# A change to a kernel

A Trainium2 kernel in Tile for eight cores. Each change is traced through the code before it is run; then its result is given, and at the end why.

## The inputs

From the reference program:

~~~python
kernel_name = 'mk_decoder_preln_d1_seqx_r4_8493af'
~~~

The reference program's inputs, by name, type and shape, before any split over the cores:

~~~text
x: bfloat16 [4, 512, 512]
ctx_1024: bfloat16 [4, 512, 256]
L0_attn_w_q: bfloat16 [512, 512]
L0_attn_w_k: bfloat16 [512, 512]
L0_attn_w_v: bfloat16 [512, 512]
L0_attn_w_o: bfloat16 [512, 512]
L0_xattn_in_proj_w: bfloat16 [512, 256]
L0_xattn_conv_w: bfloat16 [512, 4]
L0_xattn_conv_b: bfloat16 [512]
L0_xattn_x_proj_w: bfloat16 [48, 512]
L0_xattn_dt_proj_w: bfloat16 [512, 16]
L0_xattn_dt_proj_b: bfloat16 [512]
L0_xattn_A_log: bfloat16 [512, 16]
L0_xattn_D: bfloat16 [512]
L0_ffn_router_w: bfloat16 [8, 512]
L0_ffn_w_gate: bfloat16 [8, 352, 512]
L0_ffn_w_up: bfloat16 [8, 352, 512]
L0_ffn_w_down: bfloat16 [8, 512, 352]
~~~

## The kernel

This version passes the check below. Parts that the changes do not touch are left out, as marked.

~~~python
import numpy as np
import ml_dtypes
import concourse.bass as bass
from concourse import mybir
from concourse.libnrt import PhysicalAddress, get_dma_mask_from_physical, logical_to_physical_core_id
F32 = mybir.dt.float32
BF = mybir.dt.bfloat16
ACT = mybir.ActivationFunctionType
OP = mybir.AluOpType
AX = mybir.AxisListType
MAGIC = 12582912.0
NEG = -1e30
ALL = ("core_a", "core_b", "hbm")
def input_shard_spec():
    b = ("core_a", "core_b")
    return {
        "x": (b, None, None),
        "ctx_1024": (b, None, None),
        "L0_ffn_w_gate": (ALL, None, None),
        "L0_ffn_w_up": (ALL, None, None),
        "L0_ffn_w_down": (ALL, None, None),
    }
C_ID, C_M, C_OWN, C_OTH, C_BLK, C_TRI, C_IOT, C_W = 0, 128, 384, 1408, 1664, 1668, 1796, 1924
DENSE = 2
CAP = 64
def _route(arm, rank):
    phys = logical_to_physical_core_id(arm.logical - arm.logical % 8 + rank, arm.node_id_4)
    pa = PhysicalAddress.from_phys(phys)
    return pa.pnc, pa.rid, get_dma_mask_from_physical(arm.pa.phys, phys)
# ... lines 30 to 47 left out
def kernel(tc, ins, outs):
    nc = tc.nc
    V, S, T, G, Q = nc.vector, nc.scalar, nc.tensor, nc.gpsimd, nc.sync
# ... lines 51 to 58 left out
    with contextlib.ExitStack() as st:
        sb = st.enter_context(tc.tile_pool(name="sb", bufs=1))
        wk = st.enter_context(tc.tile_pool(name="wk", bufs=2))
        mm = st.enter_context(tc.tile_pool(name="mm", bufs=3, space=bass.MemoryType.PSUM))
        db = st.enter_context(tc.tile_pool(name="db", bufs=2, space=bass.MemoryType.PSUM))
        ya = st.enter_context(tc.tile_pool(name="ya", bufs=1, space=bass.MemoryType.PSUM))
        def ps(shape=(128, 512), dt=F32):
            return mm.tile(list(shape), dt, name="mmt", tag="mm")
        def fs(shape=(128, 512), dt=F32):
            return db.tile(list(shape), dt, name="pf", tag="db")
        def fy(a, shape=(128, 512), dt=F32):
            return ya.tile(list(shape), dt, name="pfy", tag=f"y{a % 2}")
        cst = sb.tile([128, C_W], BF, name="cst")
        ID = cst[:, C_ID:C_ID + 128]
        MSK = cst[:, C_M:C_M + 256]
        ones_f = sb.tile([128, 128], F32, name="ones_f")
        G.memset(ones_f[:], 1.0)
        def after(a, b, sync=False):
            kind = mybir.DependencyClass.Sync if sync else mybir.DependencyClass.NoSync
            tc.add_manual_dep(a.ins, b.ins.name, mybir.DependencyInfo(kind, mybir.DependencyReason.DATA), reason="order")
        cx = sb.tile([128, 4, 256], BF, name="cx", tag="cxt")
        S.dma_start(out=cx[:], in_=ctx[0].rearrange("(a p) d -> p a d", p=128))
        S.dma_start(out=cst[:, 0:128], in_=table[0, :, 0:128])
        wown = sb.tile([128, 2, 512], BF, name="wown", tag="wown")
# ... lines 83 to 85 left out
        ip = sb.tile([128, 2, 2, 256], BF, name="ip", tag="ipt")
# ... lines 87 to 89 left out
        cw = sb.tile([128, 2, 2, 4], BF, name="cw")
# ... lines 91 to 93 left out
        xs = sb.tile([128, 2, 2, 512], BF, name="xs")
# ... lines 95 to 97 left out
        vec = sb.tile([128, 8], BF, name="vec")
        def vload(col, name, k):
            v = ins[name][:].rearrange("(j k p) -> p j k", j=2, k=2)
            with nc.allow_non_contiguous_dma("small vectors"):
                Q.dma_start(out=vec[:, col:col + 2], in_=v[:, :, bass.ds(k, 1)].rearrange("p j k -> p (j k)"))
# ... lines 103 to 106 left out
        xp = sb.tile([48, 2, 2, 128], BF, name="xp")
# ... lines 108 to 110 left out
        dtw = sb.tile([128, 2, 16], BF, name="dtw")
        Q.dma_start(out=dtw[:], in_=ins["L0_xattn_dt_proj_w"][:, :].rearrange("(j k p) d -> p j k d", j=2, k=2)[:, :, bass.ds(hb_s, 1), :])
        al = sb.tile([128, 2, 16], BF, name="al")
        Q.dma_start(out=al[:], in_=ins["L0_xattn_A_log"][:, :].rearrange("(j k p) d -> p j k d", j=2, k=2)[:, :, bass.ds(hb_s, 1), :])
        Q.dma_start(out=cst[:, 128:C_W], in_=table[bass.ds(hb_s, 1), :, 128:C_W].rearrange("a p w -> p (a w)"))
        wg = sb.tile([128, 3, 512], BF, name="wg", tag="wgt")
        wu = sb.tile([128, 3, 512], BF, name="wu", tag="wut")
# ... lines 118 to 120 left out
        wd = sb.tile([128, 4, 352], BF, name="wd", tag="wdt")
        Q.dma_start(out=wd[:], in_=ins["L0_ffn_w_down"][0].rearrange("(a p) i -> p a i", p=128))
        rw = sb.tile([8, 512], BF, name="rw")
        Q.dma_start(out=rw[:], in_=ins["L0_ffn_router_w"][:, :])
        wab_all = sb.tile([128, 8, 2], F32, name="wab_all")
        wt_all = sb.tile([128, 8, 1024], BF, name="wt_all")
        ex_all = nc.dram_tensor("ex_all", [8, 128, 4352], BF)
        grec = [sb.tile([128, 256], BF, name=f"grec{i}") for i in range(2)]
# ... lines 129 to 132 left out
        wabs = sb.tile([128, 2], F32, name="wabs")
        wsum = sb.tile([128, 4], F32, name="wsum")
        G.memset(wsum[:], 0.0)
        wm = sb.tile([128, 4], F32, name="wm")
        thr = sb.tile([128, 4], F32, name="thr")
        tq = sb.tile([128, 2, 512], BF, name="tq", tag="tqx")
        wT = sb.tile([128, 2, 4, 128], BF, name="wT")
        vecf = sb.tile([128, 8], F32, name="vecf")
        ctxT = sb.tile([128, 2, 512], BF, name="ctxT", tag="cth")
        ipT = sb.tile([128, 2, 4, 128], BF, name="ipT", tag="iph")
        xz = sb.tile([128, 4, 515], BF, name="xz", tag="xz")
        G.memset(xz[:, :, 0:3], 0.0)
        u = sb.tile([128, 4, 512], BF, name="u", tag="ux1")
        xpT = sb.tile([128, 4, 48], BF, name="xpT")
        dtT = sb.tile([16, 2, 128], BF, name="dtT")
        xd = sb.tile([48, 512], BF, name="xd")
        cs = nc.dram_tensor("c_scratch", [16, 512], BF)
        Cb = sb.tile([128, 16, 512], BF, name="Cb", tag="big16")
        Bt = sb.tile([128, 4, 16], BF, name="Bt")
        du = sb.tile([128, 2, 512], BF, name="du", tag="dut")
        duT = sb.tile([128, 4, 2, 128], BF, name="duT")
        A = sb.tile([128, 2, 16], F32, name="A")
        st6 = sb.tile([128, 4, 6], F32, name="st6")
        mv = sb.tile([128, 4, 2], F32, name="mv")
        xc = sb.tile([128, 4, 512], F32, name="xc", tag="f8")
        amax = sb.tile([128, 4], F32, name="amax")
        rstd = sb.tile([128, 4], F32, name="rstd")
        esc = sb.tile([128, 1], F32, name="esc")
        lim = sb.tile([1, 1], F32, name="lim")
        fb = sb.tile([128, 1], F32, name="fb")
        dgD = sb.tile([128, 2, 128], BF, name="dgD")
        dgc = wk.tile([128, 4, 4, 128], BF, name="dgc", tag="pT")
        dgcs = [dgc[:, a, :, :] for a in range(4)]
        def rsqrt(dst, var_ap, n, nm):
            t = sb.tile([128, n], F32, name=nm + "_t")
            e = sb.tile([128, n], F32, name=nm + "_e")
            G.memset(e[:], -0.5)
            V.tensor_scalar(out=t[:], in0=var_ap, scalar1=1e-5, scalar2=None, op0=OP.add)
            G.tensor_tensor(out=dst, in0=t[:], in1=e[:], op=OP.pow)
        def weight_mean():
            for m in range(2):
                pr = slice(64 * m, 64 * m + 64)
                V.tensor_reduce(out=wsum[pr, m:4:2], in_=wab_all[pr].rearrange("p r i -> p i r"), axis=AX.X, op=OP.add)
            pw = ps()
            T.matmul(pw[:, 0:4], lhsT=ones_f[:], rhs=wsum[:], start=True, stop=True)
            V.tensor_copy(vecf[:], vec[:])
            V.tensor_scalar(out=wm[:], in0=pw[:, 0:4], scalar1=1.0 / 262144.0, scalar2=1e-5, op0=OP.mult, op1=OP.max)
            for m in range(2):
                sl = slice(64 * m, 64 * m + 64)
                V.tensor_scalar(out=thr[sl, 0:2], in0=wm[sl, m:4:2], scalar1=0.5, scalar2=None, op0=OP.mult)
            V.tensor_scalar(out=thr[:, 2:4], in0=thr[:, 0:2], scalar1=-1.0, scalar2=None, op0=OP.mult)
        def ternary(i):
            pos = wk.tile([128, 512], BF, name="pos", tag="pos")
            V.tensor_scalar(out=pos[:], in0=wown[:, i, :], scalar1=thr[:, i:i + 1], scalar2=None, op0=OP.is_gt)
            V.scalar_tensor_tensor(out=tq[:, i, :], in0=wown[:, i, :], scalar=thr[:, 2 + i:3 + i], in1=pos[:], op0=OP.is_lt, op1=OP.subtract)
        def ternary_t(i):
            pt = ps((128, 512), BF)
            for eb in range(4):
                T.transpose(pt[:, eb * 128:(eb + 1) * 128], tq[:, i, eb * 128:(eb + 1) * 128], ID)
            return S.copy(out=wT[:, i, :, :].rearrange("p b c -> p (b c)"), in_=pt[:])
        ID_f = sb.tile([128, 128], F32, name="ID_f")
        warm = sb.tile([128, 1], F32, name="warm")
        def table_load(func):
            S.activation(out=warm[:], in_=ones_f[:, 0:1], func=func)
        def proj_in(a):
            p = fs()
            for d in range(2):
                T.matmul(p[:], lhsT=ipT[:, d, a, :], rhs=ctxT[:, d, :], start=d == 0, stop=d == 1)
            S.copy(out=xz[:, a, 3:515], in_=p[:])
        def conv_w(a):
            with tc.high_priority():
                G.tensor_tensor(out=dgcs[a], in0=ID.unsqueeze(1).to_broadcast([128, 4, 128]), in1=cw[:, a // 2, a % 2, :].unsqueeze(2).to_broadcast([128, 4, 128]), op=OP.mult)
        def conv(a):
            p = fy(a)
            for jj in range(4):
                T.matmul(p[:], lhsT=dgcs[a][:, jj, :], rhs=xz[:, a, jj:jj + 512], start=jj == 0, stop=jj == 3)
            cbc = (a // 2) + 2 * (a % 2)
            S.activation(out=u[:, a, :], in_=p[:], func=ACT.Silu, bias=vecf[:, cbc:cbc + 1])
        def ln(s):
            xin = xs[:, s // 2, s % 2, :]
            V.bn_stats(out=st6[:, s, :], in_=xin)
        def ln_mean(s):
            V.bn_aggr(out=mv[:, s, :], in_=st6[:, s, :])
        def ln_center(s):
            V.tensor_scalar(out=xc[:, s, :], in0=xs[:, s // 2, s % 2, :], scalar1=mv[:, s, 0:1], scalar2=None, op0=OP.subtract)
        def ln_peak(s):
            V.tensor_reduce(out=amax[:, s:s + 1], in_=xc[:, s, :], axis=AX.X, op=OP.max, apply_absolute_value=True)
        exT = sb.tile([128, 4352], BF, name="exT", tag="e9")
# ... lines 221 to 224 left out
        rT = sb.tile([128, 4, 8], BF, name="rT")
        def expert_t(lo, hi):
            for c in range(lo, hi):
                pool_, tag = (ya, "av") if c < 2 else (ya, f"y{c % 2}") if c < 4 else (mm, "mm") if c < 7 else (ya, "av") if c % 2 else (mm, "mm")
                if c == 11:
                    p = pool_.tile([128, 4, 8], BF, name="pe", tag=tag)
# ... lines 231 to 233 left out
                elif c < 8:
                    src, dst, hb = (wg, gT, c) if c < 4 else (wu, uT, c - 4)
                    p = pool_.tile([128, 352], BF, name="pe", tag=tag)
# ... lines 237 to 240 left out
                else:
                    ib = c - 8
                    n = 128 if ib < 2 else 96
                    p = pool_.tile([128, 512], BF, name="pe", tag=tag)
# ... lines 245 to 247 left out
        ENG = mybir.EngineType
        with tc.manual_schedule(engines={ENG.DVE, ENG.Activation, ENG.PE}):
# ... lines 250 to 284 left out
            conv(2)
            p = fs((128, 4, 48), BF)
            for a in range(4):
                T.transpose(p[:, a, :], xp[:, a // 2, a % 2, :], ID[0:48, 0:48])
            S.copy(out=xpT[:], in_=p[:])
            p = fs((16, 2, 128), BF)
            for j in range(2):
                T.transpose(p[:, j, :], dtw[:, j, :], ID)
            S.copy(out=dtT[:], in_=p[:])
            expert_t(0, 1)
            conv(3)
# ... lines 296 to 310 left out
            for j in range(2):
                G.tensor_scalar(out=dgD[:, j, :], in0=ID, scalar1=vecf[:, 6 + j:7 + j], scalar2=1.0, op0=OP.mult, op1=OP.mult)
            p = fs((48, 512))
            for a in range(4):
                T.matmul(p[:], lhsT=xpT[:, a, :], rhs=u[:, a, :], start=a == 0, stop=a == 3)
            S.copy(out=xd[:], in_=p[:])
            Q.dma_start(out=cs[:, :], in_=xd[32:48, :])
            cb_dma = []
            for lo, hi in ((0, 3), (3, 16)):
                cb_dma.append(Q.dma_start(out=Cb[:, lo:hi, :].rearrange("p n l -> p (n l)"), in_=cs[lo:hi, :].rearrange("n l -> (n l)").partition_broadcast(128)))
            after(cb_dma[1], wt_last, sync=True)
            expert_t(1, 2)
            pd = [fs() for _ in range(2)]
            for j in range(2):
                T.matmul(pd[j][:], lhsT=dtT[:, j, :], rhs=xd[0:16, :], start=True, stop=True)
            delta = sb.tile([128, 2, 512], F32, name="delta", tag="xz")
# ... lines 327 to 330 left out
            pB = ya.tile([128, 4, 16], F32, name="pB", tag="av")
            for tb in range(4):
                for a in range(4):
                    T.matmul(pB[:, tb, :], lhsT=u[:, a, tb * 128:(tb + 1) * 128], rhs=xpT[:, a, 16:32], start=a == 0, stop=a == 3)
            S.copy(out=Bt[:], in_=pB[:])
            expert_t(2, 7)
            G.tensor_copy(ID_f[:], ID)
            G.tensor_copy(fb[:], MSK[:, 128:129])
        wtv = wt_all[:].rearrange("p r (i e m c) -> p r i e m c", i=2, e=4, m=2)
        def WT(m, eb):
            return wtv[:, :, m // 2, eb, m % 2, :]
        def WQK(m, eb, ob):
            return wqk[:, m, eb, 2 * ob:2 * ob + 2, :].rearrange("p r c -> p (r c)")
        IDb4 = ID.unsqueeze(1).to_broadcast([128, 4, 128])
        negm = sb.tile([128, 2, 16], BF, name="negm")
        qz = sb.tile([128, 4, 2, 4, 128], BF, name="qz", tag="q9")
        G.memset(qz[:].rearrange("p a b c d -> p (a b c d)"), 0.0)
        xqk = sb.tile([128, 4352], BF, name="xqk", tag="x9")
        kT = xqk[:, 2048:4096].rearrange("p (a b) -> p a b", a=4)
        va = sb.tile([128, 4, 16, 33], BF, name="va", tag="vat")
        G.memset(va[:, :, :, 32:33].rearrange("p a b c -> p (a b c)"), 1.0)
        sq = sb.tile([128, 4, 6, 128], BF, name="sq", tag="sq")
        qT = sb.tile([128, 4, 2, 128], BF, name="qT", tag="qon")
        am = sb.tile([128, 4], F32, name="am")
        sc = sb.tile([128, 4], F32, name="sc")
        isx = sb.tile([128, 4], F32, name="isx")
        xq = kT
        xqT = xqk[:, 0:2048].rearrange("p (a b c) -> p a b c", a=4, b=4)
        wqk = sb.tile([128, 2, 4, 8, 64], BF, name="wqk", tag="w9")
        BLK = cst[:, C_BLK:C_BLK + 4]
        nm = sb.tile([128, 2], BF, name="nm")
        bd = sb.tile([1, 2], F32, name="bd")
        flag = sb.tile([1, 1], mybir.dt.int32, name="flag")
        st2 = sb.tile([128, 2, 6], F32, name="st2")
        mv2 = sb.tile([128, 2, 2], F32, name="mv2")
        rs2 = sb.tile([128, 2], F32, name="rs2")
        nb2 = sb.tile([128, 2], F32, name="nb2")
        gx = sb.tile([128, 4, 512], F32, name="gx", tag="f8")
        gate, x2 = gx[:, 0:2, :], gx[:, 2:4, :]
        yps = [ya.tile([128, 512], F32, name=f"y{j}", tag=f"y{j}") for j in range(2)]
        dgBs, dAs, pbs, hs, hcs = {}, {}, {}, {}, {}
        tmp, ont = {}, {}
        def inputs(j):
            V.tensor_tensor(out=du[:, j, :], in0=delta[:, j, :], in1=u[:, 2 * j, :], op=OP.mult)
            p = fs((128, 4, 128), BF)
            for tb in range(4):
                T.transpose(p[:, tb, :], du[:, j, tb * 128:(tb + 1) * 128], ID)
            S.copy(out=duT[:, :, j, :], in_=p[:])
        def decay(k):
            n, j = k // 2, k % 2
            dAs[k] = wk.tile([128, 512], F32, name="dA", tag="dA", bufs=6)
            S.activation(out=dAs[k][:], in_=delta[:, j, :], func=ACT.Exp, scale=A[:, j, n:n + 1])
        def diag_b(n):
            dgBs[n] = wk.tile([128, 4, 128], BF, name="dgB", tag="dgB")
            G.tensor_tensor(out=dgBs[n][:], in0=IDb4, in1=Bt[:, :, n:n + 1].to_broadcast([128, 4, 128]), op=OP.mult)
        def drive(k):
            n, j = k // 2, k % 2
            pbs[k] = db.tile([128, 512], F32, name="pb", tag="db")
            for tb in range(4):
                T.matmul(pbs[k][:, tb * 128:(tb + 1) * 128], lhsT=duT[:, tb, j, :], rhs=dgBs[n][:, tb, :], start=True, stop=True)
        def run(k):
            hs[k] = wk.tile([128, 512], BF, name="h", tag="h", bufs=5)
            V.tensor_tensor_scan(out=hs[k][:], data0=dAs.pop(k)[:], data1=pbs.pop(k)[:], initial=0.0, op0=OP.mult, op1=OP.add)
        ON_V = (0, 2, 4, 6, 7, 8, 9, 14, 20, 26, 30, 31)
        def contract(k):
            hcs[k] = wk.tile([128, 512], BF, name="hc", tag="hc", bufs=4)
            (V if k in ON_V else G).tensor_tensor(out=hcs[k][:], in0=hs.pop(k)[:], in1=Cb[:, k // 2, :], op=OP.mult)
        def accumulate(k):
            T.matmul(yps[k % 2][:], lhsT=ID, rhs=hcs.pop(k)[:], start=False, stop=k // 2 == 15)
        def quant_x(s):
            t = wk.tile([128, 512], F32, name="qt", tag="qt")
            V.tensor_scalar(out=t[:], in0=xc[:, s, :], scalar1=sc[:, s:s + 1], scalar2=MAGIC, op0=OP.mult, op1=OP.add)
            V.tensor_scalar(out=xq[:, s, :], in0=t[:], scalar1=MAGIC, scalar2=isx[:, s:s + 1], op0=OP.subtract, op1=OP.mult)
            p = ps((128, 4, 128), BF)
            for eb in range(4):
                T.transpose(p[:, eb, :], xq[:, s, eb * 128:(eb + 1) * 128], ID)
            S.copy(out=xqT[:, :, s, :], in_=p[:])
        def proj_q(ob):
            p = ps((128, 2, 128))
            for eb in range(4):
                T.matmul(p[:], lhsT=WQK(0, eb, ob), rhs=xqT[:, eb, 0:4:2, :], start=eb == 0, stop=eb == 3)
            S.copy(out=qT[:, ob, :, :], in_=p[:])
            S.activation(out=sq[:, ob, 0:2, :], in_=p[:], func=ACT.Square)
        def spread_q(ob):
            for h in range(4):
                pr = slice(32 * h, 32 * h + 32)
                V.tensor_copy(qz[pr, ob, :, h, :], qT[pr, ob, :, :])
        def proj_k(ob):
            p = ps()
            for eb in range(4):
                T.matmul(p[:], lhsT=WQK(1, eb, ob), rhs=xqT[:, eb, :, :], start=eb == 0, stop=eb == 3)
            S.copy(out=kT[:, ob, :], in_=p[:])
            if ob == 3:
                S.activation(out=sq[:, ob, 2:6, :].rearrange("p a b -> p (a b)"), in_=p[:], func=ACT.Square)
            else:
                G.tensor_tensor(out=sq[:, ob, 2:6, :].rearrange("p a b -> p (a b)"), in0=kT[:, ob, :], in1=kT[:, ob, :], op=OP.mult)
        def proj_v(s):
            p = ps()
            for eb in range(4):
                T.matmul(p[:], lhsT=xqT[:, eb, s, :], rhs=WT(2, eb), start=eb == 0, stop=eb == 3)
            S.copy(out=va[:, s, :, 0:32], in_=p[:].rearrange("p (h d) -> p h d", d=32))
        def norms():
            p = tmp["pn"] = ps((128, 32, 4))
            for ob in range(4):
                for t in range(8):
                    T.matmul(p[:, 16 * (t // 4) + 4 * ob + t % 4, :], lhsT=sq[:, ob, t % 2 if t < 4 else t - 2, :], rhs=BLK, start=True, stop=True)
        def norm_max():
            V.tensor_reduce(out=nm[:], in_=tmp["pn"][:].rearrange("p (g a) b -> p g (a b)", g=2), axis=AX.X, op=OP.max)
        def norm_row():
            p = tmp["pr"] = ps((1, 2, 128))
            for a in range(2):
                T.matmul(p[:, a, :], lhsT=nm[:, a:a + 1], rhs=ID, start=True, stop=True)
        def scales():
            V.scalar_tensor_tensor(out=esc[:], in0=wm[:, 0:1], scalar=float(1.0 / np.sqrt(32.0).astype(np.float32)), in1=wm[:, 1:2], op0=OP.mult, op1=OP.mult)
            V.tensor_tensor(out=lim[:], in0=esc[0:1, :], in1=esc[0:1, :], op=OP.mult)
            V.reciprocal(out=lim[:], in_=lim[:])
            V.tensor_scalar(out=lim[:], in0=lim[:], scalar1=3600.0, scalar2=None, op0=OP.mult)
        def bound():
            V.tensor_reduce(out=bd[:], in_=tmp["pr"][:], axis=AX.X, op=OP.max)
            V.scalar_tensor_tensor(out=flag[:], in0=bd[:, 0:1], scalar=bd[:, 1:2], in1=lim[:], op0=OP.mult, op1=OP.is_ge)
        def maxima():
            rv = nc.values_load(flag[0:1, 0:1], engines=(ENG.PE, ENG.DVE), min_val=0, max_val=1)
            with tc.If(rv > 0):
                for j in range(2):
                    if j == 0:
                        for h2 in range(8):
                            p = ps((128, 2, 256))
                            T.matmul(p[:], lhsT=ID, rhs=MSK.unsqueeze(1).to_broadcast([128, 2, 256]), start=True, stop=False, skip_group_check=True)
                            for q in range(2):
                                h = 2 * h2 + q
                                T.matmul(p[:, q, :], lhsT=qz[:, h // 4, 0, h % 4, :], rhs=kT[:, h // 4, 0:256], start=False, stop=q == 1, skip_group_check=True)
                            V.tensor_reduce(out=negm[:, 0, 2 * h2:2 * h2 + 2], in_=p[:], axis=AX.X, op=OP.max, negate=True)
                    else:
                        for h in range(16):
                            p = ps()
                            T.matmul(p[:], lhsT=qz[:, h // 4, 1, h % 4, :], rhs=kT[:, h // 4, :], start=True, stop=False, skip_group_check=True)
                            T.matmul(p[:, 256:512], lhsT=ID, rhs=MSK, start=False, stop=True, skip_group_check=True)
                            V.tensor_reduce(out=negm[:, 1, h:h + 1], in_=p[:], axis=AX.X, op=OP.max, negate=True)
        def score(j, ob, kb):
            nkb = 2 + 2 * j
            if kb == 0:
                tmp["pT", j, ob] = wk.tile([128, 4, 4, 128], BF, name="pT", tag="pT")
            p = ps((128, 4, 128))
            msk = kb - (nkb - 2)
            T.matmul(p[:], lhsT=kT[:, ob, kb * 128:(kb + 1) * 128], rhs=qz[:, ob, j, :, :], start=True, stop=False, skip_group_check=True)
            if msk == 0:
                T.matmul(p[:], lhsT=MSK[:, 0:128], rhs=IDb4, start=False, stop=False, skip_group_check=True)
            for h4 in range(4):
                T.matmul(p[:, h4, :], lhsT=negm[:, j, 4 * ob + h4:4 * ob + h4 + 1].to_broadcast([128, 128]), rhs=ID, start=False, stop=h4 == 3, skip_group_check=True)
            bias = dict(bias=fb[:]) if msk == 1 else {}
            S.activation(out=tmp["pT", j, ob][:, kb, :, :], in_=p[:], func=ACT.Exp, scale=esc[:], **bias)
        def mix(j, ob):
            nkb = 2 + 2 * j
            half, o2 = ob // 2, ob % 2
            if o2 == 0:
                tmp["av"] = ya.tile([128, 8, 33], F32, name="av", tag="av")
            pT = tmp.pop(("pT", j, ob))
            for h4 in range(4):
                for kb in range(nkb):
                    T.matmul(tmp["av"][:, o2 * 4 + h4, :], lhsT=pT[:, kb, h4, :], rhs=va[:, kb, ob * 4 + h4, :], start=kb == 0, stop=kb == nkb - 1)
            if o2 == 1:
                avs = tmp["avs", j, half] = wk.tile([128, 8, 33], F32, name="avs", tag="avs")
                S.copy(out=avs[:], in_=tmp["av"][:])
        def fin(j, half):
            if half == 0:
                ont[j] = sb.tile([128, 16, 32], F32, name=f"on{j}", tag="qon")
            avs = tmp["avs", j, half]
            rec = wk.tile([128, 8], F32, name="rec", tag="rec")
            V.reciprocal(out=rec[:], in_=avs[:, :, 32])
            V.tensor_tensor(out=ont[j][:, half * 8:half * 8 + 8, :], in0=avs[:, :, 0:32], in1=rec[:].unsqueeze(2).to_broadcast([128, 8, 32]), op=OP.mult)
        def quant(j):
            onf = ont[j][:].rearrange("p h d -> p (h d)")
            oa = tmp["oa", j] = sb.tile([128, 4], F32, name=f"oa{j}")
# ... lines 504 to 509 left out
            t = wk.tile([128, 512], F32, name="qt", tag="qt")
            V.tensor_scalar(out=t[:], in0=onf, scalar1=oa[:, 2:3], scalar2=MAGIC, op0=OP.mult, op1=OP.add)
            ai = tmp["ai", j] = wk.tile([128, 512], BF, name="ai", tag="ai")
            V.tensor_scalar(out=ai[:], in0=t[:], scalar1=MAGIC, scalar2=None, op0=OP.subtract)
        def turn(j):
            p = ps((128, 4, 128), BF)
            for eb in range(4):
                T.transpose(p[:, eb, :], tmp["ai", j][:, eb * 128:(eb + 1) * 128], ID)
            aT = tmp["aT", j] = wk.tile([128, 4, 128], BF, name="aT", tag="aT")
            S.copy(out=aT[:], in_=p[:])
        def project(j):
            p = tmp["po", j] = ps()
            for eb in range(4):
                T.matmul(p[:], lhsT=tmp["aT", j][:, eb, :], rhs=WT(3, eb), start=eb == 0, stop=eb == 3)
        def residual(j):
            if j == 0:
                tmp["x1"] = sb.tile([128, 2, 512], F32, name="x1", tag="ux1")[:]
            x1 = tmp["x1"]
            V.scalar_tensor_tensor(out=x1[:, j, :], in0=tmp["po", j][:], scalar=tmp["oa", j][:, 3:4], in1=xs[:, j, 0, :], op0=OP.mult, op1=OP.add)
            V.bn_stats(out=st2[:, j, :], in_=x1[:, j, :])
            V.bn_aggr(out=mv2[:, j, :], in_=st2[:, j, :])
            rsqrt(rs2[:, j:j + 1], mv2[:, j, 1:2], 1, f"r2{j}")
        def shift(j):
            V.scalar_tensor_tensor(out=nb2[:, j:j + 1], in0=mv2[:, j, 0:1], scalar=-1.0, in1=rs2[:, j:j + 1], op0=OP.mult, op1=OP.mult)
        def gates():
            for j in range(2):
                S.activation(out=gate[:, j, :], in_=tmp["x1"][:, j, :], func=ACT.Silu, scale=rs2[:, j:j + 1], bias=nb2[:, j:j + 1])
        def preload():
            table_load(ACT.Silu)
        gsb2 = sb.tile([128, 2, 2, 256], BF, name="gsb", tag="ipt")
        gsb = [gsb2[:, i, :, :] for i in range(2)]
        gsend2 = sb.tile([128, 2, 2, 128], BF, name="gsend", tag="cxt")
        x3s = sb.tile([128, 2, 512], BF, name="x3", tag="tqx")
        SELP = [cst[:, C_OTH + k * 128:C_OTH + (k + 1) * 128] for k in range(2)]
        SELO = [cst[:, C_OWN + k * 128:C_OWN + (k + 1) * 128] for k in range(2)]
        st3 = sb.tile([128, 2, 6], F32, name="st3")
        mv3 = sb.tile([128, 2, 2], F32, name="mv3")
        rs3 = sb.tile([128, 2], F32, name="rs3")
        hT2 = sb.tile([128, 2, 4, 128], BF, name="hT", tag="cth")
        hTs = [hT2[:, i, :, :] for i in range(2)]
        cbcs = []
        comb = sb.tile([128, 2, 8], BF, name="comb")
        th, lg, srt, ex, ge = (sb.tile([128, 2, 8], F32, name=n) for n in ("th", "lg", "srt", "ex", "ge"))
        mkb = sb.tile([128, 2, 8], BF, name="mkb")
        posm = sb.tile([128, 2, 8], F32, name="posm")
        zz = sb.tile([128, 2, 4], F32, name="zz")
        def fsx(i, shape=(128, 512), dt=F32):
            return fs(shape, dt)
        def gated(i):
            for je in range(2):
                V.tensor_tensor(out=gsb[i][:, je, :], in0=yps[je][:, 256 * i:256 * i + 256], in1=gate[:, je, 256 * i:256 * i + 256], op=OP.mult)
        def carry(i):
            p = tmp["px", i] = fs() if i else ya.tile([128, 512], F32, name="px", tag="av")
            T.matmul(p[:], lhsT=ID_f[:], rhs=tmp["x1"][:, i, :], start=True, stop=False, skip_group_check=True)
        def exchange(i):
            gsend = gsend2[:, i, :, :]
            p = fsx(i, (128, 2, 128))
            for je in range(2):
                for k in range(2):
                    T.matmul(p[:, je, :], lhsT=gsb[i][:, je, k * 128:(k + 1) * 128], rhs=SELP[k], start=k == 0, stop=k == 1)
            S.copy(out=gsend, in_=p[:])
            for arm in tc.SwitchCoreId([ENG.Pool], n=256):
                pnc, rid, mask = _route(arm, (arm.logical % 8) ^ 1)
# ... lines 573 to 578 left out
            for je in range(2):
                for k in range(2):
                    c0 = je * 256 + k * 128
                    T.matmul(p[:, c0:c0 + 128], lhsT=gsb[i][:, je, k * 128:(k + 1) * 128], rhs=SELO[k], start=False, stop=False, skip_group_check=True)
        def receive(i):
            p = tmp["px", i]
            for je in range(2):
                for k in range(2):
                    c0 = je * 256 + k * 128
                    T.matmul(p[:, c0:c0 + 128], lhsT=SELP[k], rhs=grec[i][:, je * 128:(je + 1) * 128], start=False, stop=(je == 1 and k == 1), skip_group_check=True)
        def stats3(i):
            V.bn_stats(out=st3[:, i, :], in_=tmp["px", i][:])
            V.bn_aggr(out=mv3[:, i, :], in_=st3[:, i, :])
            rsqrt(rs3[:, i:i + 1], mv3[:, i, 1:2], 1, f"r3{i}")
        def keep_warm(n):
            p = ps()
            for _ in range(n):
                T.matmul(p[:], lhsT=ID, rhs=Cb[:, 0, :], start=True, stop=True)
        def norm3(i):
            if i == 0:
                tmp["h3"] = sb.tile([128, 2, 512], BF, name="h3", tag="iph")
            V.tensor_scalar(out=tmp["h3"][:, i, :], in0=tmp["px", i][:], scalar1=mv3[:, i, 0:1], scalar2=rs3[:, i:i + 1], op0=OP.subtract, op1=OP.mult)
        def keep_x2(i):
            S.copy(out=x2[:, i, :], in_=tmp["px", i][:])
        def turn3(i):
            h3 = tmp["h3"][:, i, :]
            p = fsx(i, (128, 4, 128), BF)
            for hb in range(4):
                T.transpose(p[:, hb, :], h3[:, hb * 128:(hb + 1) * 128], ID)
            S.copy(out=hTs[i], in_=p[:])
        def logits(i):
            p = tmp["plg", i] = fsx(i, (128, 8))
            for hb in range(4):
                T.matmul(p[:], lhsT=hTs[i][:, hb, :], rhs=rT[:, hb, :], start=hb == 0, stop=hb == 3)
        def route_a(i):
            V.tensor_copy(lg[:, i, :], tmp["plg", i][:])
            V.max(out=srt[:, i, :], in_=lg[:, i, :])
            V.tensor_scalar(out=ex[:, i, :], in0=lg[:, i, :], scalar1=srt[:, i, 0:1], scalar2=None, op0=OP.subtract)
            S.activation(out=th[:, i, :], in_=ex[:, i, :], func=ACT.Tanh, scale=0.5)
            V.tensor_scalar(out=mkb[:, i, :], in0=lg[:, i, :], scalar1=srt[:, i, 1:2], scalar2=None, op0=OP.is_ge)
        def route_b(i):
            V.tensor_scalar(out=ex[:, i, :], in0=th[:, i, :], scalar1=-1.0, scalar2=1.0, op0=OP.mult, op1=OP.add)
            V.reciprocal(out=ex[:, i, :], in_=ex[:, i, :])
            V.scalar_tensor_tensor(out=ex[:, i, :], in0=th[:, i, :], scalar=1.0, in1=ex[:, i, :], op0=OP.add, op1=OP.mult)
            V.tensor_tensor(out=ge[:, i, :], in0=mkb[:, i, :], in1=ex[:, i, :], op=OP.mult)
            V.tensor_reduce(out=zz[:, i, 0:1], in_=ex[:, i, :], axis=AX.X, op=OP.add)
            V.tensor_reduce(out=zz[:, i, 1:2], in_=ge[:, i, :], axis=AX.X, op=OP.add)
            V.scalar_tensor_tensor(out=zz[:, i, 2:3], in0=zz[:, i, 0:1], scalar=1e-20, in1=zz[:, i, 1:2], op0=OP.mult, op1=OP.add)
            V.reciprocal(out=zz[:, i, 3:4], in_=zz[:, i, 2:3])
            V.tensor_scalar(out=comb[:, i, :], in0=ge[:, i, :], scalar1=zz[:, i, 3:4], scalar2=None, op0=OP.mult)
        def route_c(i):
            if i == 0:
                cbc = sb.tile([128, 2, DENSE, 128], BF, name="cbc", tag="vat")
                cbcs.extend(cbc[:, j, :, :] for j in range(2))
            p = fsx(i, (128, DENSE, 128))
            for e in range(DENSE):
                T.matmul(p[:, e, :], lhsT=comb[:, i, e:e + 1].to_broadcast([128, 128]), rhs=ID, start=True, stop=True)
            S.copy(out=cbcs[i], in_=p[:])
        NS = 8 - DENSE
        TRI = cst[:, C_TRI:C_TRI + 128]
        full = sb.tile([1, 1], mybir.dt.int32, name="full")
        most = sb.tile([1, 1], F32, name="most")
        def count(i):
            p = tmp["pc", i] = ya.tile([128, 8], F32, name="pc", tag="av")
            T.matmul(p[:], lhsT=TRI, rhs=mkb[:, i, :], start=True, stop=True)
        def place(i, rnd=0):
            if i == 0:
                tmp["pl", rnd] = sb.tile([128, NS, 2, CAP], BF, name=f"pl{rnd}", tag="wdt")
            if rnd == 0:
                V.tensor_tensor(out=posm[:, i, :], in0=tmp["pc", i][:], in1=mkb[:, i, :], op=OP.mult)
            V.tensor_tensor(out=tmp["pl", rnd][:, :, i, :], in0=posm[:, i, DENSE:8].unsqueeze(2).to_broadcast([128, NS, CAP]),
                            in1=cst[:, C_IOT + CAP * rnd:C_IOT + CAP * rnd + CAP].unsqueeze(1).to_broadcast([128, NS, CAP]), op=OP.is_equal)
        def crowded():
            p = ya.tile([1, 16], F32, name="pf", tag="av")
            T.matmul(p[:], lhsT=TRI[:, 127:128], rhs=mkb[:].rearrange("p a b -> p (a b)"), start=True, stop=True)
            V.tensor_reduce(out=most[:], in_=p[:], axis=AX.X, op=OP.max)
            V.tensor_scalar(out=full[:], in0=most[:], scalar1=CAP + 0.5, scalar2=None, op0=OP.is_gt)
        def place_w(i, rnd=0):
            if i == 0:
                tmp["pw", rnd] = sb.tile([128, NS, 2, CAP], BF, name=f"pw{rnd}", tag="wut")
            V.tensor_tensor(out=tmp["pw", rnd][:, :, i, :], in0=tmp["pl", rnd][:, :, i, :], in1=comb[:, i, DENSE:8].unsqueeze(2).to_broadcast([128, NS, CAP]), op=OP.mult)
        def place_z(rnd=0):
            t = tmp["pt", rnd] = sb.tile([128, NS, 2, 128], BF, name=f"pt{rnd}", tag="ux1" if rnd else "wgt")
            for i in range(2):
                (V if rnd else G).memset(t[CAP * (1 - i):CAP * (1 - i) + CAP, :, i, :], 0.0)
        def place_t(rnd=0):
            t = tmp["pt", rnd]
            for lo in range(0, NS, 4):
                n = min(4, NS - lo)
                p = fs((128, n, 128), BF)
                for q in range(n):
                    T.transpose(p[:, q, :], tmp["pw", rnd][:, lo + q, :, :].rearrange("p i s -> p (i s)"), ID)
                for i in range(2):
                    pr = slice(CAP * i, CAP * i + CAP)
                    S.copy(out=t[pr, lo:lo + n, i, :], in_=p[pr])
        exw, accs, a2s = {}, {}, {}
        ring, turns = {}, {"sg": 0, "a1": 3, "a2": 6}
        def slot(tag, n):
            if not ring:
                ring[0] = sb.tile([128, 8, 3, 128], BF, name="moe", tag="sq")
            c = ring[tag] = ring.get(tag, -1) + 1
            return ring[0][:, turns[tag] + c % n, :, :]
        def load(e):
            exw[e] = sb.tile([128, 4352], BF, name=f"exw{e}", tag=("exa", "exb", "exc", "w9", "e9", "q9", "x9", "big16")[e])[:]
            Q.dma_start(out=exw[e], in_=ex_all[e, :, :])
        def gate_up(i, e, xin=None):
            xin = hTs[i] if xin is None else xin
            pgu = [ps((128, 3, 128)) for _ in range(2)]
            for w in range(2):
                for ib in range(3):
                    for hb in range(4):
                        c0 = w * 1408 + hb * 352 + ib * 128
                        T.matmul(pgu[w][:, ib, :], lhsT=exw[e][:, c0:c0 + 128], rhs=xin[:, hb, :], start=hb == 0, stop=hb == 3)
            sg = slot("sg", 3)
            S.activation(out=sg, in_=pgu[0][:], func=ACT.Silu)
            a2s[i, e] = pgu[1], sg
        def mul(i, e, a1=None):
            pu, sg = a2s.pop((i, e))
            a1 = a2s[i, e] = slot("a1", 3) if a1 is None else a1
            V.tensor_tensor(out=a1, in0=pu[:], in1=sg, op=OP.mult)
        def weigh(i, e):
            a1 = a2s.pop((i, e))
            if i and "keep" not in tmp:
                tmp["keep"] = sb.tile([128, 2, 3, 128], BF, name="a2k", tag="dut")
            a2 = a2s[i, e] = tmp["keep"][:, e, :, :] if i else slot("a2", 2)
            V.tensor_tensor(out=a2, in0=a1, in1=cbcs[i][:, e:e + 1, :].to_broadcast([128, 3, 128]), op=OP.mult)
        def down(i, e, first=False):
            if first and i == 0:
                accs.update((ch, ya.tile([128, 512], F32, name=f"acc{ch}", tag=f"y{ch}")) for ch in range(2))
            a2 = a2s.pop((i, e)) if i == 0 else a2s[i, e]
            for ch in range(2 - i):
                for ib in range(3):
                    n = 128 if ib < 2 else 96
                    c0 = 2816 + 512 * ib + 256 * ch
                    T.matmul(accs[ch][:, 256 * i:256 * i + 256], lhsT=a2[0:n, ib, :], rhs=exw[e][0:n, c0:c0 + 256], start=first and i == 0 and ib == 0, stop=False, skip_group_check=True)
        def gather(e):
            p = fs((128, 4, 2, CAP))
            for hb in range(4):
                for i in range(2):
                    T.matmul(p[:, hb, i, :], lhsT=tmp["h3"][:, i, hb * 128:(hb + 1) * 128], rhs=tmp["pl", 0][:, e - DENSE, i, :], start=True, stop=True)
            xg = tmp["xg", e] = wk.tile([128, 4, 128], BF, name="xg", tag="hc", bufs=4)
            S.copy(out=xg[:].rearrange("p a b -> p (a b)"), in_=p[:].rearrange("p a i s -> p (a i s)"))
        def gate_up_g(e):
            gate_up(2, e, tmp.pop(("xg", e)))
        def mul_g(e):
            if e == DENSE:
                tmp["a1x"] = [sb.tile([128, 5, 3, 128], BF, name="a1x", tag="xz"), sb.tile([128, 2, 3, 128], BF, name="a1y", tag="wown")]
            c = e - DENSE
            mul(2, e, tmp["a1x"][c // 5][:, c % 5, :, :])
        def down_g(e, ch):
            a1 = a2s[2, e]
            p = ya.tile([128, 256], F32, name="py", tag="av") if ch == 0 or e % 2 else fs((128, 256))
            for ib in range(3):
                n = 128 if ib < 2 else 96
                c0 = 2816 + 512 * ib + 256 * ch
                T.matmul(p[:], lhsT=a1[0:n, ib, :], rhs=exw[e][0:n, c0:c0 + 256], start=ib == 0, stop=ib == 2)
            yg = tmp["yg", e, ch] = wk.tile([128, 256], BF, name="yg", tag="hc", bufs=4) if ch and e == 7 else wk.tile([128, 256], BF, name="yg", tag="h", bufs=5)
            if ch and e % 2:
                V.tensor_copy(yg[:], p[:])
            else:
                S.copy(out=yg[:], in_=p[:])
        def scatter(e, ch, last=False):
            yg = tmp["yg", e, ch]
            for i in range(2 - ch):
                T.matmul(accs[ch][:, 256 * i:256 * i + 256], lhsT=tmp["pt", 0][:, e - DENSE, i, :], rhs=yg[:], start=False, stop=last and i == 1 - ch, skip_group_check=True)
        def quarter():
            p = accs[2] = ps((128, 256))
            for e in range(DENSE):
                for ib in range(3):
                    n = 128 if ib < 2 else 96
                    c0 = 2816 + 512 * ib + 256
                    T.matmul(p[:], lhsT=a2s[1, e][0:n, ib, :], rhs=exw[e][0:n, c0:c0 + 256], start=e == 0 and ib == 0, stop=False)
        def scatter_q(e, last=False):
            T.matmul(accs[2][:], lhsT=tmp["pt", 0][:, e - DENSE, 1, :], rhs=tmp["yg", e, 1][:], start=False, stop=last)
        def overflow():
            with tc.If(tmp["rv"] > 0):
                for i in range(2):
                    place(i, 1)
                for i in range(2):
                    place_w(i, 1)
                place_z(1)
                place_t(1)
                xg = [wk.tile([128, 4, 2, CAP], BF, name="xg2", tag="dA", bufs=6) for _ in range(NS)]
                for hb in range(4):
                    for i in range(2):
                        p = fs((128, NS, CAP))
                        T.matmul(p[:], lhsT=tmp["h3"][:, i, hb * 128:(hb + 1) * 128], rhs=tmp["pl", 1][:, :, i, :], start=True, stop=True)
                        for c in range(NS):
                            (S.copy if c % 2 else V.tensor_copy)(out=xg[c][:, hb, i, :], in_=p[:, c, :])
                for e in range(DENSE, 8):
                    x = xg[e - DENSE]
                    pgu = [ps((128, 352)) for _ in range(2)]
                    for w in range(2):
                        for hb in range(4):
                            c0 = w * 1408 + hb * 352
                            T.matmul(pgu[w][:], lhsT=x[:, hb, :, :].rearrange("p i s -> p (i s)"), rhs=exw[e][:, c0:c0 + 352], start=hb == 0, stop=hb == 3)
                    sg = slot("sg", 3).rearrange("p a b -> p (a b)")[:, 0:352]
                    S.activation(out=sg, in_=pgu[0][:], func=ACT.Silu)
                    a1 = slot("a1", 3).rearrange("p a b -> p (a b)")[:, 0:352]
                    V.tensor_tensor(out=a1, in0=pgu[1][:], in1=sg, op=OP.mult)
                    p = fs((128, 3, 128), BF)
                    for ib in range(3):
                        n = 128 if ib < 2 else 96
                        T.transpose(p[0:n, ib, :], a1[:, ib * 128:ib * 128 + n], ID)
                    aT = slot("a2", 2)
                    S.copy(out=aT[:, 0:2, :], in_=p[:, 0:2, :])
                    S.copy(out=aT[0:96, 2, :], in_=p[0:96, 2, :])
                    p = ya.tile([128, 512], F32, name="py", tag="av")
                    for ib in range(3):
                        n = 128 if ib < 2 else 96
                        T.matmul(p[:], lhsT=aT[0:n, ib, :], rhs=exw[e][0:n, 2816 + 512 * ib:3328 + 512 * ib], start=ib == 0, stop=ib == 2)
                    yg = wk.tile([128, 512], BF, name="yg2", tag="h", bufs=5)
                    S.copy(out=yg[:], in_=p[:])
                    p = fs((128, 256))
                    T.matmul(p[:], lhsT=tmp["pt", 1][:, e - DENSE, 1, :], rhs=yg[:, 256:512], start=True, stop=True)
                    V.tensor_tensor(out=x2[:, 1, 256:512], in0=p[:], in1=x2[:, 1, 256:512], op=OP.add)
                    for i in range(2):
                        for ch in range(2 - i):
                            T.matmul(accs[ch][:, 256 * i:256 * i + 256], lhsT=tmp["pt", 1][:, e - DENSE, i, :], rhs=yg[:, 256 * ch:256 * ch + 256], start=False, stop=False, skip_group_check=True)
        def read_full():
            tmp["rv"] = nc.values_load(full[0:1, 0:1], engines=(ENG.PE, ENG.DVE, ENG.Activation), min_val=0, max_val=1)
        PARTS = ((range(2), 0, 0, 512), (range(1), 256, 512, 256), (range(1, 2), 256, 768, 256))
        def total(c):
            halves, col, lo, n = PARTS[c]
            x3 = x3s[:].rearrange("p a b -> p (a b)")[:, lo:lo + n]
            xin = x2[:, halves[0]:halves[-1] + 1, col:col + 256]
            V.tensor_tensor(out=x3.rearrange("p (i h) -> p i h", h=256), in0=accs[c][:, 0:n].rearrange("p (i h) -> p i h", h=256), in1=xin, op=OP.add)
            tmp["x3", c] = x3, wt_all[:].rearrange("p r c -> p (r c)")[:, 8 * lo:8 * (lo + n)].rearrange("p (r h) -> p r h", r=8)
        def deliver(*parts):
            if parts[0] == 0:
                tmp["c2"] = st.enter_context(tc.collective(replica_groups=groups, shared_outs=[wt_all[:]], sems=3))
# ... lines 810 to 828 left out
        def send_experts():
            inc = cc.remote_dma_broadcast_einops(ex_all[:, :, :], exT[:], remote_sem=sem_e, repeat="R p f -> S R p f")
            cc.wait_inc(sem_e, inc, acquire=[ex_all[:, :, :]])
        slots = {
            0: ([], [(proj_q, 0), (proj_k, 0)]),
            1: ([(spread_q, 0)], [(proj_q, 1)]),
            2: ([], [(proj_k, 1)]),
            3: ([(spread_q, 1)], [(proj_q, 2)]),
            4: ([], [(proj_k, 2), (expert_t, 7, 9)]),
# ... lines 838 to 857 left out
            25: ([], []),
            26: ([(fin, 1, 1), (quant, 1)], [(drive, 28), (turn, 1)]),
            27: ([], [(drive, 29), (project, 1)]),
            28: ([], []),
            29: ([(residual, 1)], []),
            30: ([(shift, 1)], [(preload,), (gates,)]),
            31: ([], [(carry, 0)]),
        }
        def end_exchange():
            cst_st.close()
        late = [
            (gated, 0), (exchange, 0), (gated, 1), (exchange, 1), (end_exchange,), (receive, 0), (stats3, 0), (receive, 1), (stats3, 1), (keep_warm, 6), (norm3, 0), (turn3, 0), (keep_x2, 0),
            (keep_warm, 2), (logits, 0), (gate_up, 0, 0), (place_z,), (route_a, 0), (norm3, 1), (turn3, 1), (route_b, 0),
            (gate_up, 0, 1), (count, 0), (logits, 1), (route_c, 0), (mul, 0, 0), (route_a, 1), (keep_x2, 1), (gate_up, 1, 0),
            (place, 0), (count, 1), (mul, 0, 1), (weigh, 0, 0), (down, 0, 0, True), (place, 1), (gate_up, 1, 1), (mul, 1, 0), (weigh, 0, 1),
            (crowded,), (down, 0, 1), (gather, 2), (route_b, 1), (read_full,), (gather, 3), (mul, 1, 1), (route_c, 1), (gate_up_g, 2),
            (weigh, 1, 0), (weigh, 1, 1), (down, 1, 0), (down, 1, 1), (place_w, 0), (place_w, 1), (mul_g, 2),
        ]
        for e in range(DENSE, 8):
            if e + 2 < 8:
                late.append((gather, e + 2))
            if e + 1 < 8:
                late.append((gate_up_g, e + 1))
            if e == DENSE:
                late.append((place_t,))
            if e == 7:
                late += [(scatter, 6, 0), (overflow,)]
            late.append((down_g, e, 0))
            if e + 1 < 8:
                late.append((mul_g, e + 1))
            if DENSE < e < 7:
                late.append((scatter, e - 1, 0))
        late += [(down_g, DENSE, 1), (scatter, 7, 0, True), (total, 0), (deliver, 0)]
        for e in range(DENSE, 8):
            if e + 1 < 8:
                late.append((down_g, e + 1, 1))
            else:
                late += [(quarter,)] + [(scatter_q, d) for d in range(DENSE, 7)]
            late.append((scatter, e, 1, e == 7))
        late += [(total, 1), (scatter_q, 7, True), (total, 2), (deliver, 1, 2)]
        with tc.manual_schedule(engines={ENG.DVE, ENG.Activation, ENG.PE, ENG.SP, ENG.Pool}):
            V.tensor_tensor(out=am[:], in0=amax[:], in1=rstd[:], op=OP.mult)
            V.tensor_scalar(out=am[:], in0=am[:], scalar1=1e-5, scalar2=None, op0=OP.max)
            V.tensor_scalar(out=isx[:], in0=am[:], scalar1=1.0 / 127.0, scalar2=None, op0=OP.mult)
            V.reciprocal(out=sc[:], in_=isx[:])
            V.tensor_tensor(out=sc[:], in0=sc[:], in1=rstd[:], op=OP.mult)
            for j in range(2):
                T.matmul(yps[j][:], lhsT=dgD[:, j, :], rhs=u[:, 2 * j, :], start=True, stop=False)
            quant_x(0)
            inputs(0)
            diag_b(0)
            inputs(1)
# ... lines 910 to 922 left out
            for k in range(32):
                on_vector, meanwhile = slots[k]
                if k % 2 == 0 and k + 4 < 32:
                    diag_b(k // 2 + 2)
                run(k)
                if k > 0:
                    contract(k - 1)
                while ahead[0] < min(32, k + 3 if k < 8 else 12 if k == 8 else 15 if k < 11 else k + 5):
                    decay(ahead[0])
                    ahead[0] += 1
                for step in on_vector + meanwhile:
                    if step[0] is drive and k > 2:
                        accumulate(k - 3)
                    step[0](*step[1:])
                if k + 2 < 32 and k + 2 not in pbs:
                    if k > 2:
                        accumulate(k - 3)
# ... lines 940 to 947 left out
            for k in range(29, 32):
                accumulate(k)
            for step in late:
                step[0](*step[1:])
~~~

## The check

Each version is built for the chip and then run in the instruction-level simulator with its race detector on. The run must end, and the outputs must be finite and agree with the reference within bounds. A version can fail by a data race, a semaphore race, a deadlock, NaN or inf, wrong values, a read of memory that it has not written, or a refusal by the build. The simulator fills memory that was never written with NaN and refuses most reads of bytes that still belong to an earlier tile. Tile gives a tile its slot at its first write; tiles of one tag take their slots in the order in which the code first writes them, while other ready work may be reordered; a deadlock over slots is found when the kernel is built.

## Change 1, to the kernel above

~~~diff
--- before.py
+++ after.py
@@ -657,6 +657,20 @@
             if i == 0:
                 tmp["pw", rnd] = sb.tile([128, NS, 2, CAP], BF, name=f"pw{rnd}", tag="wut")
             V.tensor_tensor(out=tmp["pw", rnd][:, :, i, :], in0=tmp["pl", rnd][:, :, i, :], in1=comb[:, i, DENSE:8].unsqueeze(2).to_broadcast([128, NS, CAP]), op=OP.mult)
+        def pair_w(i):
+            if i == 0:
+                tmp["pw", 0] = sb.tile([128, NS // 2, 2, 2, CAP], BF, name="pw0", tag="wut")
+            V.tensor_tensor(out=tmp["pw", 0][:, :, i, :, :], in0=tmp["pl", 0][:, :, i, :].rearrange("p (a e) s -> p a e s", e=2),
+                            in1=comb[:, i, DENSE:8].rearrange("p (a e) -> p a e", e=2).unsqueeze(3).to_broadcast([128, NS // 2, 2, CAP]), op=OP.mult)
+        def pair_t():
+            t = tmp["pt", 0] = sb.tile([128, NS // 2, 2, 128], BF, name="pt0", tag="wgt")
+            for lo in range(0, NS // 2, 2):
+                n = min(2, NS // 2 - lo)
+                p = fs((128, n, 2, 128), BF)
+                for q in range(n):
+                    for i in range(2):
+                        T.transpose(p[:, q, i, :], tmp["pw", 0][:, lo + q, i, :, :].rearrange("p e s -> p (e s)"), ID)
+                S.copy(out=t[:, lo:lo + n, :, :], in_=p[:])
         def place_z(rnd=0):
             t = tmp["pt", rnd] = sb.tile([128, NS, 2, 128], BF, name=f"pt{rnd}", tag="ux1" if rnd else "wgt")
             for i in range(2):
@@ -732,15 +746,16 @@
                 n = 128 if ib < 2 else 96
                 c0 = 2816 + 512 * ib + 256 * ch
                 T.matmul(p[:], lhsT=a1[0:n, ib, :], rhs=exw[e][0:n, c0:c0 + 256], start=ib == 0, stop=ib == 2)
-            yg = tmp["yg", e, ch] = wk.tile([128, 256], BF, name="yg", tag="hc", bufs=4) if ch and e == 7 else wk.tile([128, 256], BF, name="yg", tag="h", bufs=5)
-            if ch and e % 2:
-                V.tensor_copy(yg[:], p[:])
-            else:
-                S.copy(out=yg[:], in_=p[:])
-        def scatter(e, ch, last=False):
-            yg = tmp["yg", e, ch]
+            c = (e - DENSE) // 2
+            half = slice(CAP * (e % 2), CAP * (e % 2) + CAP)
+            if e % 2 == 0:
+                tmp["yg", c, ch] = wk.tile([128, 2, 256], BF, name="yg", tag="h", bufs=5)
+            yg = tmp["yg", c, ch]
+            S.copy(out=yg[half, 0, :], in_=p[0:CAP])
+            V.tensor_copy(yg[half, 1, :], p[CAP:2 * CAP])
+        def scatter(c, ch, last=False):
             for i in range(2 - ch):
-                T.matmul(accs[ch][:, 256 * i:256 * i + 256], lhsT=tmp["pt", 0][:, e - DENSE, i, :], rhs=yg[:], start=False, stop=last and i == 1 - ch, skip_group_check=True)
+                T.matmul(accs[ch][:, 256 * i:256 * i + 256], lhsT=tmp["pt", 0][:, c, i, :], rhs=tmp["yg", c, ch][:, i, :], start=False, stop=last and i == 1 - ch, skip_group_check=True)
         def quarter():
             p = accs[2] = ps((128, 256))
             for e in range(DENSE):
@@ -748,8 +763,8 @@
                     n = 128 if ib < 2 else 96
                     c0 = 2816 + 512 * ib + 256
                     T.matmul(p[:], lhsT=a2s[1, e][0:n, ib, :], rhs=exw[e][0:n, c0:c0 + 256], start=e == 0 and ib == 0, stop=False)
-        def scatter_q(e, last=False):
-            T.matmul(accs[2][:], lhsT=tmp["pt", 0][:, e - DENSE, 1, :], rhs=tmp["yg", e, 1][:], start=False, stop=last)
+        def scatter_q(c, last=False):
+            T.matmul(accs[2][:], lhsT=tmp["pt", 0][:, c, 1, :], rhs=tmp["yg", c, 1][:, 1, :], start=False, stop=last)
         def overflow():
             with tc.If(tmp["rv"] > 0):
                 for i in range(2):
@@ -867,11 +882,11 @@
             cst_st.close()
         late = [
             (gated, 0), (exchange, 0), (gated, 1), (exchange, 1), (end_exchange,), (receive, 0), (stats3, 0), (receive, 1), (stats3, 1), (keep_warm, 6), (norm3, 0), (turn3, 0), (keep_x2, 0),
-            (keep_warm, 2), (logits, 0), (gate_up, 0, 0), (place_z,), (route_a, 0), (norm3, 1), (turn3, 1), (route_b, 0),
+            (keep_warm, 2), (logits, 0), (gate_up, 0, 0), (route_a, 0), (norm3, 1), (turn3, 1), (route_b, 0),
             (gate_up, 0, 1), (count, 0), (logits, 1), (route_c, 0), (mul, 0, 0), (route_a, 1), (keep_x2, 1), (gate_up, 1, 0),
             (place, 0), (count, 1), (mul, 0, 1), (weigh, 0, 0), (down, 0, 0, True), (place, 1), (gate_up, 1, 1), (mul, 1, 0), (weigh, 0, 1),
             (crowded,), (down, 0, 1), (gather, 2), (route_b, 1), (read_full,), (gather, 3), (mul, 1, 1), (route_c, 1), (gate_up_g, 2),
-            (weigh, 1, 0), (weigh, 1, 1), (down, 1, 0), (down, 1, 1), (place_w, 0), (place_w, 1), (mul_g, 2),
+            (weigh, 1, 0), (weigh, 1, 1), (down, 1, 0), (down, 1, 1), (pair_w, 0), (pair_w, 1), (mul_g, 2),
         ]
         for e in range(DENSE, 8):
             if e + 2 < 8:
@@ -879,22 +894,20 @@
             if e + 1 < 8:
                 late.append((gate_up_g, e + 1))
             if e == DENSE:
-                late.append((place_t,))
+                late.append((pair_t,))
             if e == 7:
-                late += [(scatter, 6, 0), (overflow,)]
+                late += [(scatter, 1, 0), (overflow,)]
             late.append((down_g, e, 0))
             if e + 1 < 8:
                 late.append((mul_g, e + 1))
-            if DENSE < e < 7:
-                late.append((scatter, e - 1, 0))
-        late += [(down_g, DENSE, 1), (scatter, 7, 0, True), (total, 0), (deliver, 0)]
-        for e in range(DENSE, 8):
-            if e + 1 < 8:
-                late.append((down_g, e + 1, 1))
-            else:
-                late += [(quarter,)] + [(scatter_q, d) for d in range(DENSE, 7)]
-            late.append((scatter, e, 1, e == 7))
-        late += [(total, 1), (scatter_q, 7, True), (total, 2), (deliver, 1, 2)]
+            if e == DENSE + 2:
+                late.append((scatter, 0, 0))
+        late += [(down_g, DENSE, 1), (scatter, 2, 0, True), (total, 0), (deliver, 0)]
+        for e in range(DENSE + 1, 8):
+            late.append((down_g, e, 1))
+            if e % 2 == 0:
+                late.append((scatter, (e - DENSE) // 2 - 1, 1))
+        late += [(quarter,), (scatter_q, 0), (scatter_q, 1), (scatter, 2, 1, True), (total, 1), (scatter_q, 2, True), (total, 2), (deliver, 1, 2)]
         with tc.manual_schedule(engines={ENG.DVE, ENG.Activation, ENG.PE, ENG.SP, ENG.Pool}):
             V.tensor_tensor(out=am[:], in0=amax[:], in1=rstd[:], op=OP.mult)
             V.tensor_scalar(out=am[:], in0=am[:], scalar1=1e-5, scalar2=None, op0=OP.max)
~~~

### Trace

1. The diff, in its order.
 - New `pair_w(i)`: writes `tmp["pw", 0]` as [128, 3, 2, 2, 64] BF in tag "wut", from `pl` and `comb`, on DVE.
 - New `pair_t()`: writes `tmp["pt", 0]` as [128, 3, 2, 128] BF in tag "wgt", through `fs` PSUM tiles.
 - `down_g`: one `yg` [128, 2, 256] per pair of experts in tag "h"; two partial copies, ACT from PSUM rows 0-63 and DVE from rows 64-127.
 - `scatter` and `scatter_q` are indexed by pair c.
 - `late`: `place_z` dropped, `place_w` and `place_t` replaced for round 0, scatters rescheduled.

2. `pair_w` shapes. `pl[:, :, i, :]` is [128, 6, 64] and splits to [128, 3, 2, 64]. `comb[:, i, DENSE:8]` is [128, 6], splits to [128, 3, 2], and `unsqueeze(3)` with the broadcast gives [128, 3, 2, 64]. The output `pw[:, :, i, :, :]` is [128, 3, 2, 64]. Is a three-level free pattern too much for `tensor_tensor`? The Trainium skill (DVE scalar operands) gives this form three 3-D patterns, and its SBUF page keeps the partition count in a separate field, so three free levels fit. The levels also fold: the output's e and s steps are 64 and 1; the a and e steps of `pl` are 256 and 128. Legal.

3. Who writes `pl` and `comb` first? `(place, 0)`, `(place, 1)`, `(route_b, 0)` and `(route_b, 1)` all stand before `(pair_w, 0)` in `late`. All of `pw` is covered: i = 0 and 1, every a, e, s. Bytes: 768 elements, 1536, equal to the old `pw0`, so tag "wut" does not grow.

4. `pair_t` trips. lo=0: n=2, p is [128, 2, 2, 128] BF, 1024 bytes, inside one bank; four transposes of [128 tokens, (e s)=128] into aligned 128-element runs; copy to `t[:, 0:2]`. lo=2: n=1, two transposes, copy to `t[:, 2:3]`. Every byte of `pt` is written, so does the loss of the memset leave holes? The old tile needed zeros because each expert filled half of the rows for each i; the new one fills all 128 rows for each (c, i). No hole. `place_z(1)` and `place_t(1)` remain defined for `overflow`, which calls them with its own "pt", 1 tile. The new `pt0` is 1536 bytes in a tag sized by `wg` at 3072.

5. Meaning of the rows. `gather` lays columns of `xg` out as (i s), so `p` in `down_g` has row 64*i + s. For e=2: `half` is 0:64; `yg[0:64, 0]` gets i=0 and `yg[0:64, 1]` gets `p[64:128]`, i=1. For e=3: `half` is 64:128. Hence `yg` row is 64*(e%2)+s with the middle index i. `pt` row is (e s) for c=(e-2)//2 and its i. `scatter(c, ch)` multiplies `pt[:, c, i, :]` by `yg[:, i, :]`, so the sum over rows is over both experts of the pair and their slots, for tokens of half i. Values agree with the former sum of two matmuls, and no cross term between i=0 and i=1 enters.

6. Copies that shift partitions: for e=2 DVE reads PSUM 64-127 and writes SBUF 0-63; for e=3 ACT reads 0-63 and writes 64-127. Is this legal? The skill's Vector page judges input and output start quadrants separately, as independent starts; each instruction here has one input, so the hang clause, which needs two SBUF inputs, does not apply. Shapes are [64, 256] on both sides, output BF in SBUF. For ACT the Trainium skill does not state a rule on differing starts; the access begins at a quadrant boundary and stays within 64 partitions.

7. ACT and DVE read the same bank of `p`. A collision? The skill's PSUM page puts collisions at bank × quadrant, and rows 0-63 and 64-127 are in different quadrants; the framework also orders same-bank pairs of two engines within a tensor. The matmul precedes both reads by tracked dependency, and the next "av" tile waits for release by both readers.

8. Are all bytes of `yg` written before a scatter? (scatter, 0, 0) is added at e=4, after down_g(2,0) and down_g(3,0). (scatter, 1, 0) at e=7 follows down_g(4,0), down_g(5,0). (scatter, 2, 0, True) follows down_g(7,0). For ch=1: the loop issues 3; 4 then scatter 0; 5; 6 then `(6-2)//2-1` = 1; 7. down_g(2,1) was issued before total 0. scatter_q 0 and 1, scatter(2,1), scatter_q 2 come after down_g(7,1). Each pair is complete.

9. Slots of tag "h", bufs=5, same 1024 bytes as `hs`. New hazard: `yg`(2, ch 0) is first written at down_g(6,0), and its last reader, scatter(2,0), comes after `overflow`, which writes six `yg2` tiles of the same tag. Would the sixth, or a fifth in ring order, wait for the held slot for ever? Counting as a ring: 32 `hs`, then yg 32, 33, 34 at slots 2, 3, 4; `yg2` 35-39 would reach slot 4 at its fifth, held by a later reader. So the question turns on ring or free pool. The allocator takes slots from a free pool, and the passing code relies on that: `px` 1, from `fs()` with bufs=2, is held until `keep_x2` 1 while `turn3(0)` and `logits(0)` each take tag "db" in turn; a ring would already stall there. With one slot held, four remain for `yg2`, each read by the matmuls of its own expert and released before the If ends.

10. After that: ch 1 holds c=0,1,2 until scatter_q, three slots, plus yg(2,0) briefly: at most four. `hc` loses the former e=7 tile; only `xg` uses it there.

11. Engine order. In `down_g`, DVE now copies before `mul_g(e+1)`. That copy needs PE's down matmuls, which need `a1` from the earlier `mul_g(e)`, and the "av" slot, freed by earlier copies. gate_up_g(e+1) on PE precedes and needs mm slots freed by `Silu` and `mul_g(e)`, both earlier. No reverse edge. At e=7, down_g follows `overflow`, whose "av" tiles end inside the block.

12. Accumulation flags: accs[0] closes in scatter(2,0,True) at i=1, accs[1] at scatter(2,1,True) with i=0=1-ch, accs[2] opens in `quarter` with start at e=0, ib=0 and closes in scatter_q(2,True). total 0, 1, 2 each follow. `start=False` elsewhere, as the columns were opened by `down`. `a2s[2, e]` is only read, so both ch passes find it.

13. Left out: parts of `exchange`, `deliver`, `expert_t`; the diff alters none of the names they share, apart from the timing of "wgt", whose earlier `wg` readers precede the section.

14. Weighing. No fault followed from any step. The riskiest access is the half-written `yg` of pair 2 kept across `overflow` in tag "h"; it is closed by the free-pool allocation that `carry(1)`'s held `fs()` tile already needs, and by `bufs=5`. Second is the partition-shifting copy, quadrant aligned. The forecast is that the version passes.

Verdict before the run: it passes the check (chance of passing: 85 in 100).

### Result

The version deadlocked.

~~~text
concourse.bass_interp.DeadlockException: Deadlock detected!
Tile yg2_2812 (needed by I-2698, BassTileConditionalBlock from kernel.py::769) is waiting for a slot of tag 'h' of pool 'wk' (bufs=5); only 1 of that tag's slots is held (by yg_2692), but this control-flow block can't start until as many are free as its body uses.
If the tiles on a line above must be live at the same time, raise bufs= for their tag or give some of them another tag.
Core 0, ins I-2971, InstMatmult from kernel.py::748 deadlocked waiting for instruction I-2959, InstMatmult from kernel.py::804 to start in instruction I-2971
Core 0, ins I-2971, InstMatmult from kernel.py::748 deadlocked waiting for instruction I-2698, BassTileConditionalBlock from kernel.py::769 to start in instruction I-2971
Core 0, ins I-2972, InstMatmult from kernel.py::748 deadlocked waiting for instruction I-2971, InstMatmult from kernel.py::748 to start in instruction I-2972
Core 0, ins I-2972, InstMatmult from kernel.py::748 deadlocked waiting for instruction I-2959, InstMatmult from kernel.py::804 to start in instruction I-2972
Core 0, ins I-2973, InstMatmult from kernel.py::748 deadlocked waiting for instruction I-2972, InstMatmult from kernel.py::748 to start in instruction I-2973
Core 0, ins I-2974, InstTensorCopy from kernel.py::754 deadlocked waiting for instruction I-2973, InstMatmult from kernel.py::748 to complete in instruction I-2974
Core 0, ins I-2974, InstTensorCopy from kernel.py::754 deadlocked waiting for instruction I-2959, InstMatmult from kernel.py::804 to start in instruction I-2974
Core 0, ins I-2974, InstTensorCopy from kernel.py::754 deadlocked waiting for instruction I-2698, BassTileConditionalBlock from kernel.py::769 to start in instruction I-2974
Core 0, ins I-2975, InstTensorCopy from kernel.py::755 deadlocked waiting for instruction 
~~~

## Trying a fix

The message says that the `tc.If` of `overflow` cannot start because `yg_2692` holds 1 slot of tag `h`, `bufs=5`. `down_g(6, 0)` makes that tile for pair 2; its other half is written by `down_g(7, 0)` and it is read by `scatter(2, 0, True)`, both after `overflow`. The body makes six `yg2` tiles in `h`, and the block waits at its entry for the slots it uses, so step 9's four remaining slots do not suffice. The sharing of one tile by experts 6 and 7 set this off. The shown wait chain runs from `down_g`'s matmuls back to the block; the message is cut. The repair must keep this tile out of every tag used in the body. Tag `hc` serves: same 1024 bytes, absent from `overflow`, its last `xg` made before. Other pairs are scattered before the block or made after it.

~~~diff
--- before.py
+++ after.py
@@ -750,5 +750,5 @@
             half = slice(CAP * (e % 2), CAP * (e % 2) + CAP)
             if e % 2 == 0:
-                tmp["yg", c, ch] = wk.tile([128, 2, 256], BF, name="yg", tag="h", bufs=5)
+                tmp["yg", c, ch] = wk.tile([128, 2, 256], BF, name="yg", tag="hc", bufs=4) if ch == 0 and e == 6 else wk.tile([128, 2, 256], BF, name="yg", tag="h", bufs=5)
             yg = tmp["yg", c, ch]
             S.copy(out=yg[half, 0, :], in_=p[0:CAP])
~~~

At the entry of `overflow` no live tile holds `h`: pairs 0 and 1 of `ch` 0 have been scattered, and all `ch` 1 tiles come later. In `hc`, `gate_up_g(7)` has its place before `down_g(6, 0)`, so the earlier `xg` tiles can be released and four slots suffice; the space total stays unchanged. The remaining risk is a second fault hidden by the build failure, such as the copies that shift partitions, but their shapes agree and their starts are quadrant aligned. Chance of passing: 87 in 100.

The patched version passed the check.

The run confirms that tag `hc` takes the pair-2 tile and that the build then completes; the patched version was not run on a chip. The patch cures the fault for the check and gives up no part of the change. The cause's "keep this tile out of every tag used in the body" is too strict: enough free slots in a shared tag would do. Seven buffers for `h` would cover the held tile and the six `yg2` tiles, but that was not tried, and the printed code does not show whether the memory has room. Whether six buffers would do is open, because the body makes six tiles of `h` and may then use all six slots.

## Why change 1 failed

A Tile `If` is scheduled as one discrete unit, and by the message it waits at its entry for all the slots that its body uses of a tag. The scheduled engines keep program order, so a slot whose last reader stands behind the block never comes free for it. Before the change, `(scatter, 6, 0)` stood before `(overflow,)` and `down_g(7, 0)` after it, so no `yg` spanned the block.

On a chip. The build stops while the instructions are being ordered, so no program exists and nothing reaches a chip.

The trace in hindsight. Step 9 reached the exact place and closed it wrongly, with "With one slot held, four remain for `yg2`". That treats tiles inside `tc.If` as taking slots one by one while the block runs. The `px` precedent it leans on is straight-line code and says nothing about a conditional. The passing order of `late`, in which no `yg` is live across `(overflow,)`, was there to set against it.

Step 11 only checked that the "av" tiles end inside the block, not whether the block can start, so its "No reverse edge" is false at e == 7. Step 14 inherits step 9's closing.

To carry over. When a change lengthens a tile's life so that it spans a Tile `If`, count the slots that the tiles made in the whole body use of that tile's tag, because the block starts only when that many are free. Compare the held tiles at the block's position, not at each allocation inside it.
